# A change to a kernel

A Trainium2 kernel in Tile. Each change is traced through the code before it is run; then its result is given, and at the end why.

## The inputs

The reference program's inputs, by name, type and shape:

~~~text
L0_attn_hidden_states: float32 [8, 256, 128]
L0_attn_Wq: float32 [256, 128]
L0_attn_Wk: float32 [256, 128]
L0_attn_Wv: float32 [1024, 128]
L0_attn_Wo: float32 [128, 1024]
L0_attn_g_weight: float32 [64]
L0_ffn_gate_w: float32 [2, 128]
L0_ffn_w1: float32 [2, 128, 512]
L0_ffn_b1: float32 [2, 512]
L0_ffn_w2: float32 [2, 512, 128]
L0_ffn_b2: float32 [2, 128]
L0_ffn_sw1: float32 [128, 512]
L0_ffn_sb1: float32 [512]
L0_ffn_sw2: float32 [512, 128]
L0_ffn_sb2: float32 [128]
L1_attn_W_qkv: float32 [128, 384]
L1_attn_W_o: float32 [128, 128]
L1_ffn_Wg: float32 [8, 128]
L1_ffn_W1: float32 [8, 256, 128]
L1_ffn_W2: float32 [8, 256, 128]
L1_ffn_W3: float32 [8, 128, 256]
~~~

## The kernel

This version passes the check below. Parts that the changes do not touch are left out, as marked.

~~~python
import math
from contextlib import ExitStack
import numpy as np
import concourse.bass as bass
import concourse.tile as tile
from concourse import mybir
from concourse.masks import make_identity
from concourse._compat import with_exitstack
F32 = mybir.dt.float32
BF16 = mybir.dt.bfloat16
I32 = mybir.dt.int32
AF = mybir.ActivationFunctionType
ALU = mybir.AluOpType
AX = mybir.AxisListType
P = 128
B, T, D = 8, 256, 128
NT = B * T // P
TG = 4
NG = NT // TG
GW = TG * P
NH = 16
FD = 16
HD = 64
DH = 8
HID = 512
E, F = 8, 256
NFC = E * F // P
SN = 2 * TG + E - 1
SW = D + 2
SC = 3 * P
# ... lines 31 to 34 left out
S_GW, S_WG, S_B1, S_G = 0, 2, 10, 22
C_COS, C_SIN, C_M2, C_M4, C_TRI, C_TWO, C_SEL, C_ONE, C_LOW, C_FULL, C_TILE, C_DEST, C_END = 0, 256, 512, 514, 518, 582, 614, 742, 746, 748, 752, 767, 775
# ... lines 37 to 83 left out
):
# ... lines 85 to 87 left out
    cpool = ctx.enter_context(tc.tile_pool(name="const", bufs=1))
    xpool = ctx.enter_context(tc.tile_pool(name="x", bufs=6))
    gpool = ctx.enter_context(tc.tile_pool(name="group", bufs=2))
    hpool = ctx.enter_context(tc.tile_pool(name="hidden", bufs=4))
    spool = ctx.enter_context(tc.tile_pool(name="stat", bufs=4))
# ... lines 93 to 95 left out
    wpool = layer0.enter_context(tc.tile_pool(name="work", bufs=3))
    lpool = layer0.enter_context(tc.tile_pool(name="layer0", bufs=2))
# ... lines 98 to 102 left out
    def bank(name):
        f = turns.pop(0)
        turns.append(f)
        return f(name)
# ... lines 107 to 122 left out
    cst = load(consts, C_END, "cst", nc.gpsimd)
    wv_sb = load(wv, 1024, "wv", nc.scalar, lpool)
    sml = load(small, 23, "sml", nc.gpsimd)
    wo_raw = hpool.tile([P, 8 * D], F32, tag="hid", name="wo_raw")
    nc.scalar.dma_start(wo_raw, wo)
    xs = {0: load_x(0)}
    for g in range(1, NG):
        xts[g] = load_xt(g)
        xs[g] = load_x(g)
    w1_sb = load(w1, 3 * HID, "w1", nc.sync, w0pool)
    w2_sb = load(w2, 3 * HID, "w2", nc.sync, w0pool)
    b2_sb = load(b2, D, "b2", nc.gpsimd)
# ... lines 135 to 137 left out
    ident = cpool.tile([P, P], F32, tag="ident", name="ident")
# ... lines 139 to 142 left out
        t = wpool.tile([P, SC], F32, tag="at", name=name)
# ... lines 144 to 163 left out
    before = cpool.tile([P, P], BF16, tag="before", name="before")
# ... lines 165 to 176 left out
    slots = [
        dram.tile([SN * P, SW], F32, tag=f"slots{g}", name=f"slots{g}") for g in range(NG)
    ]
    answers = [
        dram.tile([2 * GW, D], F32, tag=f"answers{g}", name=f"answers{g}") for g in range(NG)
    ]
    empty = cpool.tile([P, SW], F32, tag="empty", name="empty")
    nc.gpsimd.memset(empty, 0.0)
    nc.gpsimd.memset(empty[:, D + 1 : D + 2], 1e6)
    for t in slots:
        nc.sync.dma_start(
            t.rearrange("(t p) w -> p t w", p=P),
            empty.unsqueeze(1).broadcast_to([P, SN, SW]),
# ... lines 190 to 197 left out
    wo_sb = lpool.tile([P, 8, D], F32, tag="wo", name="wo_sb", bufs=1)
    nc.vector.tensor_scalar_mul(
        wo_sb.rearrange("p c d -> p (c d)"), wo_raw, sml[:, S_G : S_G + 1]
    )
# ... lines 202 to 214 stand in the diff
            nc.tensor.transpose(pt[:, t * P : (t + 1) * P], src[:, t, :], ident)
        if dst is None:
            dst = gpool.tile([P, GW], F32, tag="xT", name=f"xT_{name}")
        if eng is nc.scalar:
            nc.scalar.copy(dst, pt)
        else:
# ... lines 221 to 238 stand in the diff
                mv[:, t, 0:1],
                rs[:, t : t + 1],
                ALU.subtract,
                ALU.mult,
            )
        return y
    SQ_SCALE = 0.25 * math.sqrt(0.5)
    def attention0():
        two = cst[:, C_TWO : C_TWO + 32]
        sel = cst[:, C_SEL : C_SEL + P]
        xsum = spool.tile([P, B], F32, tag="xsum", name="xsum", bufs=1)
        vsum = spool.tile([P, 8, B], F32, tag="vsum", name="vsum", bufs=1)
# ... lines 251 to 256 left out
        def project(g):
            xT = xts[g]
            qTs[g] = lpool.tile([P, 2, GW], F32, tag="qT", name=f"qT_{g}")
            kTs[g] = gpool.tile([P, 4, GW], F32, tag="kT", name=f"kT_{g}")
            vs[g] = [
                hpool.tile([P, 2, NH * HD], F32, tag="hid", name=f"v_{g}_{s}") for s in range(2)
            ]
            def queries(f):
                pq = bank(f"pq_{g}_{f}")
                nc.tensor.matmul(
                    pq, wqk_sb[:, f * P : (f + 1) * P], xT, start=True, stop=True
                )
                nc.scalar.copy(qTs[g][:, f, :], pq)
            def keys(f):
                pk = bank(f"pk_{g}_{f}")
                nc.tensor.matmul(
                    pk, wqk_sb[:, (2 + f) * P : (3 + f) * P], xT, start=True, stop=True
                )
                for j in range(2):
                    nc.vector.tensor_scalar_mul(
                        kTs[g][:, 2 * f + j, :], pk, cst[:, C_M2 + j : C_M2 + j + 1]
                    )
            def values(t, hf):
                pv = bank(f"pv_{g}_{t}_{hf}")
                w = slice(hf * 512, (hf + 1) * 512)
                nc.tensor.matmul(
                    pv, xT[:, t * P : (t + 1) * P], wv_sb[:, w], start=True, stop=True
                )
                nc.scalar.copy(vs[g][t // 2][:, t % 2, w], pv)
            out = []
            for hf in range(2):
                out += [(queries, hf), (keys, hf), (values, 0, hf), (values, 1, hf)]
            out += [(values, t, hf) for hf in range(2) for t in (2, 3)]
            return out
        def sums():
            for g in range(NG):
# ... lines 293 to 310 left out
        def scores(n):
            b, f, j = n // 4, n // 2 % 2, n % 2
            g, c = b // 2, (b % 2) * T
            qT, kT = qTs[g], kTs[g]
            ps = ps_q.tile([P, 4, 512], F32, tag="q", name=f"s_{n}")
# ... lines 316 to 332 left out
            at = wpool.tile([P, 4, SC], F32, tag="at", name=f"at_{n}")
# ... lines 334 to 343 left out
        def attend0(n):
            b, s = n // 4, n % 4
            at, v = ats.pop(n), vs[b // 2][b % 2]
# ... lines 347 to 380 left out
        def norms(b):
# ... lines 382 to 388 left out
            sd = spool.tile([P, 16, 2], F32, tag="sdr", name=f"sdr_{b}")
            nc.scalar.activation(
# ... lines 391 to 393 left out
                bias=eps_rms,
                scale=1.0 / HD,
# ... lines 396 to 398 left out
            rs = lpool.tile([P, 512], F32, tag="rs", name=f"rs_{b}", bufs=1)
            nc.vector.transpose(rs, rt)
            rs0[b] = rs
        def spread(b):
            rows = dram.tile([2, 4, 512], F32, tag="norms", name=f"nr_{b}", bufs=2)
            t = lpool.tile([P, 4, 512], F32, tag="bc", name=f"bc_{b}")
            for j in range(2):
                nc.sync.dma_start(rows[j], rs0[b][j:P:32, :])
            for j in range(2):
                nc.sync.dma_start(
                    t[j * HD : (j + 1) * HD], rows[j : j + 1].broadcast_to([HD, 4, 512])
                )
            for s in range(4):
                rs0[b, s] = t[:, s, :]
        def scaled(b, s):
            if b == B - 1:
                pb = bank(f"pbc_{b}{s}")
                r = slice(32 * s, 32 * s + 32)
                nc.tensor.matmul(pb, sel[r, :], rs0[b][r, :], start=True, stop=True)
            else:
                pb = rs0[b, s]
            yn = ys.pop(4 * b + s)
            nc.vector.tensor_mul(yn, yn, pb)
            ys[b, s] = yn.rearrange("p (c t) -> p c t", c=2)
        def outputs(b, q):
            g, t = b // 2, 2 * (b % 2) + q
            if q == 0:
                pys[b] = bank(f"po_{b}")
# ... lines 427 to 435 left out
            if t == 0:
                rs0["r", g] = gpool.tile([P, TG, D], F32, tag="r", name=f"r0_{g}")
            r = rs0["r", g]
            nc.vector.tensor_add(r[:, t, :], po, xs[g][:, t, :])
            if t == TG - 1:
                xs[g] = layernorm(r, f"a{g}")
        def drain():
            t = [hpool.tile([P, 4, GW], F32, tag="hid", name=f"f0_{i}") for i in range(2)]
            at = {"x0T": t[0][:, 0, :], "x1T": t[0][:, 1, :]}
            ring = [t[0][:, 2, :], t[0][:, 3, :], t[1][:, 0, :], t[1][:, 1, :]]
            used, ps = {"hq": 0, "ps": 0}, []
            def buf(name, _):
                if name in at:
                    return at[name]
                used["hq"] += 1
                return ring[used["hq"] % 4]
            def pbank(_):
                if not ps:
# ... lines 454 to 460 stand in the diff
            f(*a)
        sums()
# ... lines 463 to 474 stand in the diff
            if n == n_steps - 2:
                first0 = drain()
                work += first0[:1]
            if n == n_steps - 1:
                work += first0[1:2]
            if n == n_steps:
                work += first0[2:]
            for b in range(B):
                k = n - 5 - 4 * b
                if k == 0:
                    norms(b)
                    if b < B - 1:
                        spread(b)
                if b < B - 1:
# ... lines 489 to 492 left out
                            scaled(b, s)
                else:
                    if k in (1, 2):
                        scaled(b, 2 * k - 2)
# ... lines 497 to 503 stand in the diff
        def split():
            pd = bank(f"pd_{g}")
            nc.tensor.matmul(pd, gdiff, got["x"], start=True, stop=True)
            got[0] = buf("x0T", g)
            nc.vector.scalar_tensor_tensor(
                got[0], pd, 0.0, got["x"], ALU.is_ge, ALU.mult
            )
            got[1] = buf("x1T", g)
            nc.gpsimd.tensor_sub(got[1], got["x"], got[0])
        def up(n):
            k = (8 + n) % 12
            ph = pbank(f"ph_{g}_{n}")
            nc.tensor.matmul(
                ph,
                w1_sb[:, k * P : (k + 1) * P],
                got[("x", 0, 1)[n // 4]],
                start=True,
                stop=True,
# ... lines 522 to 528 stand in the diff
        def down(n):
            k = (8 + n) % 12
            if n == 0:
                got["o"] = obank(f"pf_{g}")
            nc.tensor.matmul(
                got["o"],
                w2_sb[:, k * P : (k + 1) * P],
                hq.pop(n),
# ... lines 537 to 539 left out
        def back():
            got["y"] = buf("hq", f"{g}_y")
            nc.scalar.activation(got["y"], got["o"], AF.Identity, bias=b2col)
        def ended():
            pt = pbank(f"pb_{g}")
# ... lines 545 to 566 stand in the diff
            [P, GW], F32, tag=name, name=f"{name}_{g}", bufs=3 if name == "hq" else 1
        )
    def o_bank(name):
        return ps_o.tile([P, 512], F32, tag="o", name=name)
# ... lines 571 to 573 left out
        return ps_q.tile([P, 2, 512], F32, tag="q", name=name)[:, 0, :]
    def mid_done():
        nonlocal mpool
        mid_pools.close()
# ... lines 578 to 587 stand in the diff
            lpool.tile([P, 2, P], F32, tag=f"mx{i}", name=f"mx{i}", bufs=1) for i in range(2)
        ]
        for t in maxima:
            nc.gpsimd.memset(t, 0.0)
        vaug = []
        for i in range(2):
            t = lpool.tile([P, TG, NH, 32], F32, tag=f"vaug{i}", name=f"vaug{i}", bufs=1)
            nc.gpsimd.memset(t, 1.0)
            vaug.append(t)
        rows = [slice(32 * i, 32 * i + 32) for i in range(4)]
        def pairs(name):
            return [
                ps_q.tile([P, 2, 512], F32, tag="q", name=f"{name}_{h}") for h in range(2)
            ]
        def inputs(g):
            rot = {}
            def turn():
                rot["x"] = transposed(xs[g], f"b{g}", nc.scalar)
                qT = lpool.tile([P, 2, GW], F32, tag="rq", name=f"rq_{g}")
# ... lines 607 to 613 stand in the diff
                    pq, w[:, n * P : (n + 1) * P], rot["x"], start=True, stop=True
                )
                t = lpool.tile([P, 2, T], F32, tag="part", name=f"part_{g}_{n}{part}")
                nc.vector.scalar_tensor_tensor(
# ... lines 618 to 620 left out
                    cst[:, tab : tab + T].unsqueeze(1).broadcast_to([P, 2, T]),
                    ALU.mult,
                    ALU.mult,
                )
                rot[n, part] = t
                if part == 1:
                    full = lpool.tile([P, GW], F32, tag="rk", name=f"rk_{g}_{n}", bufs=1)
# ... lines 628 to 645 stand in the diff
                    nc.tensor.matmul(
                        pv[:, t * P : (t + 1) * P],
                        rot["x"][:, t * P : (t + 1) * P],
                        wqkv_sb[:, 2 * P : 3 * P],
                        start=True,
                        stop=True,
                    )
                nc.scalar.copy(
# ... lines 654 to 665 stand in the diff
            ps = pairs(f"sa_{b}{part}")
            js = slice(0, 4) if part == 0 else slice(2 * part - 2, 2 * part)
            n_low = (3, 2, 1)[part]
            q = slice(c, c + P) if part == 0 else slice(c + P, c + T)
            k = slice(c, c + P) if part == 0 else slice(c, c + T)
            for i, r in enumerate(rows):
                o = ps[i // 2][:, i % 2, :]
                nc.tensor.matmul(
                    o.rearrange("p (j k) -> p j k", j=js.stop - js.start)[:, :n_low, :],
                    qT[r, 0, q],
                    kT[r, js.start : js.start + n_low, k],
# ... lines 677 to 679 left out
            for i, r in enumerate(rows):
                if part == 1:
                    break
                o = ps[i // 2][:, i % 2, :]
                nc.tensor.matmul(
                    o.rearrange("p (j k) -> p j k", j=js.stop - js.start)[:, n_low, :],
                    qT[r, 1, q],
                    kT[r, 3, k],
# ... lines 688 to 690 left out
            for i in range(4):
                o = ps[i // 2][:, i % 2, :]
# ... lines 693 to 703 left out
            for h in range(2):
                nc.vector.tensor_reduce(
                    mx[:, 2 * h : 2 * h + 2, 3 * js.start : 3 * js.stop - 2 : 3],
                    ps[h].rearrange("p i (j k) -> p i j k", j=js.stop - js.start),
# ... lines 708 to 711 left out
        def turn_maxima(b):
            pt = bank(f"pmx_{b}")
            for q in range(2):
                nc.tensor.transpose(pt[:, q * P : (q + 1) * P], maxima[b % 2][:, q, :], ident)
            qT, c = state[b // 2][0], (b % 2) * T
            qms[b] = lpool.tile([P, 2, T], F32, tag="qm", name=f"qm_{b}")
            for j, rows_free in enumerate((low, high)):
# ... lines 719 to 726 left out
        def weights(b, part):
            kT = state[b // 2][1]
            c = (b % 2) * T
            ps = pairs(f"sb_{b}{part}")
# ... lines 731 to 760 left out
        def attend1(b, j):
# ... lines 762 to 779 left out
            if jj == 1:
                nc.scalar.copy(ysb[b][:, 2 * jp : 2 * jp + 2, :], pa)
        def turned(b, q):
            pt = bank(f"pyt_{b}{q}")
            for j in range(4):
                nc.tensor.transpose(
                    pt[:, j * P : (j + 1) * P], ysb[b][:, j, q * P : (q + 1) * P], ident
                )
            heads = pt.rearrange("p (n r) -> p n r", r=32)
            den = spool.tile([P, NH, 1], F32, tag="den", name=f"den_{b}{q}")
            nc.vector.reciprocal(den, heads[:, :, DH : DH + 1])
            if q == 0:
                aug[b] = lpool.tile([P, 2, D], F32, tag="y1", name=f"y1_{b}")
            nc.vector.tensor_mul(
                aug[b][:, q, :].rearrange("p (n d) -> p n d", d=DH),
                heads[:, :, 0:DH],
                den.broadcast_to([P, NH, DH]),
            )
        def back1(b):
            y = aug.pop(b)
            pt = bank(f"pyu_{b}")
            for q in range(2):
                nc.tensor.transpose(pt[:, q * P : (q + 1) * P], y[:, q, :], ident)
            yTs[b] = lpool.tile([P, T], F32, tag="y1T", name=f"y1T_{b}")
            nc.scalar.copy(yTs[b], pt[:, :T])
        def ended1(b):
            g, s = b // 2, b % 2
            yT = yTs.pop(b)
            po = bank(f"pz_{b}")
# ... lines 809 to 816 left out
            if s == 0:
                rs[g] = gpool.tile([P, TG, D], F32, tag="r", name=f"r2_{g}")
            nc.vector.tensor_add(
                rs[g][:, 2 * s : 2 * s + 2, :],
                po[:, : 2 * P].rearrange("p (q d) -> p q d", q=2),
# ... lines 822 to 845 stand in the diff
                    out=slots[g],
                    out_offset=bass.IndirectOffsetOnAxis(
                        ap=slot_is[g][:, t, r : r + 1], axis=0
                    ),
                    in_=pay[r][:, t, :],
                    in_offset=None,
# ... lines 852 to 872 stand in the diff
            if s == LATE:
                turns.extend([a_bank, q_bank, q_bank])
            if 0 <= b < B:
                if k == 0:
                    turn_maxima(b)
            if k % 2 == 0 and 0 <= b + 1 < B:
                largest(b + 1, k // 2)
            if k % 2 == 1 and 0 <= b < B:
                weights(b, k // 2)
            for f, *a in fixed.pop(s, ()):
# ... lines 883 to 892 stand in the diff
                n = 6
            for _ in range(min(n, len(queue))):
                f, *a = queue.pop(0)
                if f is not None:
                    f(*a)
# ... lines 898 to 911 stand in the diff
                nc.tensor.matmul(
                    pg[:, E * t : E * (t + 1)],
                    got["xT"][:, t * P : (t + 1) * P],
                    sml[:, S_WG : S_WG + E],
# ... lines 916 to 926 stand in the diff
        other = s.unsqueeze(2).broadcast_to(shape)
        own = s.unsqueeze(3).broadcast_to(shape)
        gt = spool.tile(shape, F32, tag="gt", name=f"gt_{g}", bufs=1)
        nc.vector.tensor_tensor(gt, other, own, ALU.is_gt)
        ge = spool.tile(shape, F32, tag="ge", name=f"ge_{g}", bufs=1)
        nc.vector.tensor_tensor(ge, other, own, ALU.is_ge)
        ge_f = ge.rearrange("p t a b -> p t (a b)")
        nc.vector.tensor_mul(
            ge_f,
            ge_f,
            cst[:, C_TRI : C_TRI + E * E].unsqueeze(1).broadcast_to([P, TG, E * E]),
        )
# ... lines 939 to 944 stand in the diff
        ex = spool.tile([P, TG, E], F32, tag="ex", name=f"ex_{g}")
        nc.scalar.activation(ex, s, AF.Exp)
        num = spool.tile([P, TG, E], F32, tag="num", name=f"num_{g}")
        nc.vector.scalar_tensor_tensor(num, rank, 2.0, ex, ALU.is_lt, ALU.mult)
        den = spool.tile([P, TG, 1], F32, tag="gden", name=f"gden_{g}")
        nc.vector.tensor_reduce(den, num, AX.X, ALU.add)
        rec = spool.tile([P, TG, 1], F32, tag="grec", name=f"grec_{g}")
# ... lines 952 to 963 stand in the diff
            nc.vector.tensor_reduce(pay[n][:, :, D : D + 1], w[:, :, n, :], AX.X, ALU.add)
# ... lines 965 to 972 stand in the diff
        nc.tensor.matmul(
            pc[:, : E * (n + 1)],
            before,
            chosen.rearrange("p t e -> p (t e)"),
# ... lines 977 to 979 left out
        for t in range(n):
            nc.tensor.matmul(
                pcv[:, t + 1 :, :],
                ones_bf,
                chosen[:, t : t + 1, :].broadcast_to([P, n - t, E]),
# ... lines 985 to 990 stand in the diff
        nc.vector.tensor_tensor(
            q,
            cnt[:, n, :].unsqueeze(2).broadcast_to([P, E, n]),
            cst[:, C_FULL : C_FULL + n].unsqueeze(1).broadcast_to([P, E, n]),
            ALU.is_gt,
        )
        tiles = spool.tile([P, E], F32, tag="tiles", name=f"tiles_{g}", bufs=1)
        nc.vector.tensor_reduce(tiles, q, AX.X, ALU.add)
        w = spool.tile([P, E, E], F32, tag="cw", name=f"cw_{g}", bufs=1)
        nc.vector.tensor_tensor(
            w,
            tiles.unsqueeze(1).broadcast_to([P, E, E]),
            cst[:, C_TRI : C_TRI + E * E].rearrange("p (a b) -> p a b", a=E),
            ALU.mult,
        )
        base = spool.tile([P, E], F32, tag="base", name=f"base_{g}", bufs=1)
        nc.vector.tensor_reduce(base, w, AX.X, ALU.add)
        place = spool.tile([P, n, E], F32, tag="place", name=f"place_{g}", bufs=1)
        nc.vector.scalar_tensor_tensor(
            place,
            base.unsqueeze(1).broadcast_to([P, n, E]),
            float(P),
            cnt[:, 0:n, :],
            ALU.mult,
            ALU.add,
        )
        pick2 = spool.tile([P, n, 2, E], F32, tag="pick2", name=f"pick2_{g}", bufs=1)
        nc.vector.tensor_tensor(
            pick2, ranked, place.unsqueeze(2).broadcast_to([P, n, 2, E]), ALU.mult
        )
        slot = spool.tile([P, n, 2], F32, tag="slot", name=f"slot_{g}", bufs=1)
        nc.vector.tensor_reduce(slot, pick2, AX.X, ALU.add)
        slot_i = spool.tile([P, n, 2], I32, tag="slot_i", name=f"slot_i_{g}", bufs=2)
        nc.vector.tensor_copy(slot_i, slot)
        nc.vector.tensor_add(base, base, tiles)
        u = spool.tile([P, SN, E], F32, tag="cu", name=f"cu_{g}", bufs=1)
        nc.vector.tensor_tensor(
            u,
            base.unsqueeze(1).broadcast_to([P, SN, E]),
            cst[:, C_TILE : C_TILE + SN].unsqueeze(2).broadcast_to([P, SN, E]),
            ALU.is_le,
        )
        nets = spool.tile([P, SN], F32, tag="nets", name=f"nets_{g}", bufs=1)
        nc.vector.tensor_reduce(nets, u, AX.X, ALU.add)
        nets_i = spool.tile([P, SN], I32, tag="nets_i", name=f"nets_i_{g}", bufs=3)
        nc.vector.tensor_scalar_min(nets_i, nets, float(E - 1))
        return slot_i, nets_i
# ... lines 1038 to 1044 stand in the diff
        def fetch(c):
            k = min(TG, SN - c * TG)
            xg[c] = mpool.tile([P, TG, SW], F32, tag="xg", name=f"xg_{g}{c}", bufs=3)
            nc.sync.dma_start(
                xg[c][:, :k, :],
                slots[g][c * GW : c * GW + k * P, :].rearrange("(t p) w -> p t w", p=P),
            )
        def turn_in(c):
            k = min(TG, SN - c * TG)
            pt = bank(f"px_{g}{c}")
# ... lines 1055 to 1061 stand in the diff
            nc.gpsimd.tensor_copy(di[c][:, :k], xg[c][:, :k, D + 1])
            if c + 2 < n_chunks:
                fetch(c + 2)
        def up(i):
            net[i] = nc.values_load(
                nets_i[0:1, i : i + 1],
# ... lines 1068 to 1070 left out
                skip_runtime_bounds_check_because="a count of at most 8, and no more than 7",
            )
            ph = bank(f"pg_{g}{i}")
            nc.tensor.matmul(
                ph,
                xT[i // TG][:, (i % TG) * P : (i % TG + 1) * P],
                e12_sb[:, bass.ds(net[i], 1), :].rearrange("p e f -> p (e f)"),
# ... lines 1078 to 1098 stand in the diff
            )
        def down(m):
            k = min(2, SN - 2 * m)
            po = bank(f"pd1_{g}{m}")
            yg = mpool.tile([P, 2, D], F32, tag="yg", name=f"yg_{g}{m}", bufs=3)
            for a in range(k):
                i = 2 * m + a
                for c in range(2):
                    nc.tensor.matmul(
                        po[:, a * P : (a + 1) * P],
                        hT[m][:, 2 * a + c, :],
                        e3_sb[:, bass.ds(net[i], 1), c * D : (c + 1) * D].rearrange(
                            "p e d -> p (e d)"
                        ),
                        start=(c == 0),
                        stop=(c == 1),
                    )
            for a in range(k):
# ... lines 1117 to 1123 stand in the diff
                        yg[:, a, :], po[:, a * P : (a + 1) * P], AF.Copy, scale=gt
                    )
                j = nc.gpsimd.indirect_dma_start(
                    out=answers[g],
                    out_offset=bass.IndirectOffsetOnAxis(ap=di[c][:, t : t + 1], axis=0),
                    in_=yg[:, a, :],
                    in_offset=None,
                    bounds_check=2 * GW - 1,
# ... lines 1132 to 1168 stand in the diff
        tc.manual_schedule(engines={mybir.EngineType.PE}),
    ):
        attention0()
    early.close()
    mid_pools = ExitStack()
    route = ctx.enter_context(tc.tile_pool(name="route", bufs=3, reuse_waits="tile"))
    e12_sb = load(e12, 2 * E * F, "e12", nc.sync, route).rearrange("p (e f) -> p e f", e=E)
    e3_sb = load(e3, E * F, "e3", nc.sync, route).rearrange("p (e d) -> p e d", e=E)
    lpool = ctx.enter_context(tc.tile_pool(name="layer1", bufs=2, reuse_waits="tile"))
    midpool = mid_pools.enter_context(tc.tile_pool(name="mid", bufs=1, side="right", reuse_waits="tile"))
    ps_q = ctx.enter_context(tc.tile_pool(name="ps_q", bufs=2, space=bass.MemoryType.PSUM, reuse_waits="tile"))
    ps_a = ctx.enter_context(tc.tile_pool(name="ps_a", bufs=1, space=bass.MemoryType.PSUM, reuse_waits="tile"))
# ... lines 1181 to 1187 stand in the diff
    "x",
    "xt",
    "wqk",
    "wv",
# ... lines 1192 to 1203 left out
def laid_out(i):
# ... lines 1205 to 1213 left out
    return {
        "x": i["L0_attn_hidden_states"].reshape(B * T, D),
        "wqk": np.concatenate([i["L0_attn_Wq"].T, i["L0_attn_Wk"].T], 1),
        "xt": i["L0_attn_hidden_states"].reshape(B * T, D).T,
        "wv": i["L0_attn_Wv"].reshape(NH, HD, D)[HEADS].reshape(NH * HD, D).T,
        "wo": chunks(i["L0_attn_Wo"].T.reshape(NH, HD, D)[HEADS].reshape(NH * HD, D), 8),
# ... lines 1220 to 1230 left out
        "w2": chunks(w2.reshape(12 * P, D), 12),
        "wqkv": np.concatenate([qkv[:, order], qkv[:, 2 * D :]], 1),
        "wsw": qkv[:, order].reshape(D, 2 * NH, 2, DH // 2)[:, :, ::-1].reshape(D, 2 * D),
        "wo1": i["L1_attn_W_o"].reshape(4, 4, DH, D).transpose(1, 0, 2, 3).reshape(D, D),
        "e12": np.concatenate([i["L1_ffn_W1"], i["L1_ffn_W2"]], 1).reshape(2 * E * F, D).T,
        "e3": chunks(i["L1_ffn_W3"].transpose(0, 2, 1).reshape(E * F, D), NFC),
        "consts": shape_constants(),
    }
def kernel(**inputs):
# ... lines 1240 to 1244 left out
    for name in _ORDER:
        a = np.ascontiguousarray(given[name])
        arrays[f"in_{name}"] = a
        args.append(
            nc.dram_tensor(
# ... lines 1250 to 1252 left out
    args.append(nc.dram_tensor("out_0", (B * T, D), F32, kind="ExternalOutput").ap())
# ... lines 1254 to 1257 left out
~~~

## The check

Each version is built for the chip and then run in the instruction-level simulator with its race detector on. The run must end, and the outputs must be finite and agree with the reference within bounds. A version can fail by a data race, a semaphore race, a deadlock, NaN or inf, wrong values, a read of memory that it has not written, or a refusal by the build. The simulator fills memory that was never written with NaN and refuses most reads of bytes that still belong to an earlier tile. Tile gives a tile its slot at its first write; tiles of one tag take their slots in the order in which the code first writes them, while other ready work may be reordered; a deadlock over slots is found when the kernel is built.

## Change 1, to the kernel above

~~~diff
--- before.py
+++ after.py
@@ -202,13 +202,14 @@
     ones3 = cpool.tile([3, 1], F32, tag="ones3", name="ones3")
     nc.gpsimd.memset(ones3, 1.0)
     b2col = cpool.tile([P, 1], F32, tag="b2col", name="b2col")
-    pb = bank("pb")
-    nc.tensor.matmul(pb[:, 0:1], b2_sb, ones3, start=True, stop=True)
-    nc.vector.tensor_copy(b2col, pb[:, 0:1])
     gcol = cpool.tile([P, 1], F32, tag="gcol", name="gcol")
-    nc.vector.tensor_sub(gcol, sml[:, S_GW : S_GW + 1], sml[:, S_GW + 1 : S_GW + 2])
     gdiff = cpool.tile([P, P], F32, tag="gdiff", name="gdiff")
-    nc.vector.tensor_copy(gdiff, gcol.broadcast_to([P, P]))
+    def network_constants():
+        pb = bank("pb")
+        nc.tensor.matmul(pb[:, 0:1], b2_sb, ones3, start=True, stop=True)
+        nc.vector.tensor_copy(b2col, pb[:, 0:1])
+        nc.vector.tensor_sub(gcol, sml[:, S_GW : S_GW + 1], sml[:, S_GW + 1 : S_GW + 2])
+        nc.vector.tensor_copy(gdiff, gcol.broadcast_to([P, P]))
     def transposed(src, name, eng, pbank=None, dst=None):
         pt = (pbank or bank)(f"pt_{name}")
         for t in range(TG):
@@ -221,18 +222,25 @@
             nc.vector.tensor_copy(dst, pt)
         return dst
     def layernorm(r, name, y=None):
-        mv = spool.tile([P, TG, 2], F32, tag="mv", name=f"mv_{name}")
-        for t in range(TG):
+        return scaled_rows(r, name, spreads(r, name), y)
+    def spreads(r, name):
+        n = r.shape[1]
+        mv = spool.tile([P, n, 2], F32, tag="mv", name=f"mv_{name}")
+        for t in range(n):
             st = spool.tile([P, 6], F32, tag="bn", name=f"bn_{name}_{t}")
             nc.vector.bn_stats(st, r[:, t, :])
             nc.vector.bn_aggr(mv[:, t, :], st)
-        sd = spool.tile([P, TG], F32, tag="sd", name=f"sd_{name}")
+        sd = spool.tile([P, n], F32, tag="sd", name=f"sd_{name}")
         nc.scalar.activation(sd, mv[:, :, 1], AF.Sqrt, bias=eps_ln)
-        rs = spool.tile([P, TG], F32, tag="rs", name=f"rs_{name}")
+        rs = spool.tile([P, n], F32, tag="rs", name=f"rs_{name}")
         nc.vector.reciprocal(rs, sd)
+        return mv, rs
+    def scaled_rows(r, name, spread, y=None):
+        mv, rs = spread
+        n = r.shape[1]
         if y is None:
-            y = xpool.tile([P, TG, D], F32, tag="x", name=f"x_{name}")
-        for t in range(TG):
+            y = xpool.tile([P, n, D], F32, tag="x", name=f"x_{name}")
+        for t in range(n):
             nc.vector.tensor_scalar(
                 y[:, t, :],
                 r[:, t, :],
@@ -454,7 +462,7 @@
                     ps.append(ps_q.tile([P, 4, 512], F32, tag="q", name="pf0"))
                 used["ps"] += 1
                 return ps[0][:, used["ps"] % 3, :]
-            return ffn0(0, buf, pbank, lambda _: ps[0][:, 3, :])
+            return ffn0(0, buf, pbank, lambda _: ps[0][:, 3, :], lambda n: n % 2)
         n_steps = 4 * B
         work = project(0)
         for f, *a in work[:4]:
@@ -463,12 +471,14 @@
         work = work[4:]
         for n in range(n_steps + 8):
             if n < n_steps:
-                if n % 8 == 2 and n // 8 + 1 < NG:
+                if n % 8 == 4 and n // 8 + 1 < NG:
                     work += project(n // 8 + 1)
                 scores(n)
             if 1 <= n <= n_steps:
                 attend0(n - 1)
-            for _ in range(2 if n < n_steps else 7):
+            if n == 12:
+                network_constants()
+            for _ in range((2, 2, 1, 1)[n % 4] if n < n_steps else 7):
                 if work:
                     f, *a = work.pop(0)
                     f(*a)
@@ -497,7 +507,7 @@
                         scaled(b, 2 * k - 1)
                     if k in (2, 3):
                         outputs(b, k - 2)
-    def ffn0(g, buf, pbank, obank):
+    def ffn0(g, buf, pbank, obank, even):
         got, hq = {}, {}
         def turn():
             got["x"] = transposed(xs[g], f"f{g}", nc.scalar)
@@ -522,7 +532,7 @@
             )
             h = hq[n] = buf("hq", f"{g}_{n}")
             bias = sml[:, S_B1 + k : S_B1 + k + 1]
-            if n % 3 < 2:
+            if even(n):
                 nc.scalar.activation(h, ph, AF.Relu, bias=bias)
             else:
                 nc.vector.tensor_scalar(h, ph, bias, 0.0, ALU.add, ALU.max)
@@ -545,22 +555,24 @@
             for t in range(TG):
                 w = slice(t * P, (t + 1) * P)
                 nc.tensor.transpose(pt[:, w], got["y"][:, w], ident)
-            r = gpool.tile([P, TG, D], F32, tag="r", name=f"r1_{g}")
+            r = got["r"] = gpool.tile([P, TG, D], F32, tag="r", name=f"r1_{g}")
             nc.vector.tensor_add(r, pt.rearrange("p (t d) -> p t d", t=TG), xs[g])
-            xs[g] = layernorm(r, f"f{g}")
-        out = [(turn,), (split,), (up, 0)]
-        for n in range(1, 12):
-            out += [(up, n), (down, n - 1)]
-        return out + [(down, 11), (back,), (ended,)]
+            got["s"] = spreads(r, f"f{g}")
+        def normed():
+            xs[g] = scaled_rows(got["r"], f"f{g}", got["s"])
+        out = [(turn,), (split,), (up, 0), (up, 1)]
+        for n in range(2, 12):
+            out += [(up, n), (down, n - 2)]
+        return out + [(down, 10), (down, 11), (back,), (ended,), (normed,)]
     def in_line(lists):
-        out = lists[0][:2]
+        out = lists[0][:4]
         for i, pieces in enumerate(lists):
-            body, after = pieces[2:-1], lists[i + 1] if i + 1 < len(lists) else None
-            if i:
-                body = body[1:]
-            if after:
-                body = body[:-3] + after[0:1] + body[-3:] + after[1:3]
-            out += body + pieces[-1:]
+            body, ends = pieces[4:-2], pieces[-2:]
+            if i + 1 < len(lists):
+                after = lists[i + 1]
+                body = body[:-4] + after[0:1] + body[-4:] + after[1:3]
+                ends = ends[:1] + after[3:4] + ends[1:]
+            out += body + ends
         return out
     def mid(name, g):
         return midpool.tile(
@@ -578,10 +590,13 @@
         first.close()
         mpool = ctx.enter_context(tc.tile_pool(name="layer2", bufs=2, side="right", reuse_waits="tile"))
         turns.append(o_bank)
+    slot, later = [0], None
     def second_half():
         fixed, queue = {}, []
-        def at(slot, *piece):
-            fixed.setdefault(slot, []).append(piece)
+        def at(s, *piece):
+            fixed.setdefault(s, []).append(piece)
+        nonlocal later
+        later = at
         qms, prs, aug, ysb, yTs, pas, state, rs = {}, {}, {}, {}, {}, {}, {}, {}
         low, high = cst[:, C_LOW : C_LOW + 1], cst[:, C_LOW + 1 : C_LOW + 2]
         maxima = [
@@ -607,7 +622,6 @@
                 kT = gpool.tile([P, 4, GW], F32, tag="kT", name=f"kr_{g}")
                 state[g] = qT, kT, vaug[g % 2]
             def rotated(n, part):
-                qT, kT, _ = state[g]
                 w, tab = ((wqkv_sb, C_COS), (wsw_sb, C_SIN))[part]
                 pq = bank(f"pr_{g}_{n}_{part}")
                 nc.tensor.matmul(
@@ -628,18 +642,21 @@
                     nc.gpsimd.tensor_add(
                         full.rearrange("p (s t) -> p s t", s=2), rot[n, 0], rot[n, 1]
                     )
-                    if n == 0:
-                        for j, rows_kept in enumerate((high, low)):
-                            nc.scalar.activation(qT[:, j, :], full, AF.Copy, scale=rows_kept)
-                    else:
-                        for j in range(4):
-                            nc.scalar.activation(
-                                kT[:, j, :],
-                                full,
-                                AF.Identity,
-                                scale=cst[:, C_M4 + j : C_M4 + j + 1],
-                                bias=cst[:, C_ONE + j : C_ONE + j + 1],
-                            )
+                    rot[n] = full
+            def masked(n):
+                qT, kT, _ = state[g]
+                if n == 0:
+                    for j, rows_kept in enumerate((high, low)):
+                        nc.scalar.activation(qT[:, j, :], rot[0], AF.Copy, scale=rows_kept)
+                else:
+                    for j in range(4):
+                        nc.scalar.activation(
+                            kT[:, j, :],
+                            rot[1],
+                            AF.Identity,
+                            scale=cst[:, C_M4 + j : C_M4 + j + 1],
+                            bias=cst[:, C_ONE + j : C_ONE + j + 1],
+                        )
             def values():
                 pv = bank(f"pw_{g}")
                 for t in range(TG):
@@ -654,12 +671,13 @@
                     vaug[g % 2][:, :, :, 0:DH].rearrange("p t h d -> p (t h) d"),
                     pv.rearrange("p (n d) -> p n d", d=DH),
                 )
-            s = 12 * g - 10
+            s = 12 * g - 12
             at(s, turn)
             for n in range(2):
-                at(s + 1 + n, rotated, 1 - n, 0)
-                at(s + 1 + n, rotated, 1 - n, 1)
-            at(s + 3, values)
+                at(s + 1 + 2 * n, rotated, 1 - n, 0)
+                at(s + 1 + 2 * n, rotated, 1 - n, 1)
+                at(s + 2 + 2 * n, masked, 1 - n)
+            at(s + 2, values)
         def largest(b, part):
             qT, kT, _ = state[b // 2]
             c = (b % 2) * T
@@ -822,24 +840,25 @@
                 xs[g][:, 2 * s : 2 * s + 2, :],
             )
             if s == 1:
-                pay = [
-                    route.tile([P, TG, SW], F32, tag=f"pay{r}", name=f"pay{g}{r}")
-                    for r in range(2)
-                ]
-                xs[g] = layernorm(rs[g], f"b{g}", pay[0][:, :, 0:D])
-                nc.scalar.copy(pay[1][:, :, 0:D], xs[g])
-                routed(g, pay, 6 * (b + 2) + 2)
-        nets, slot_is, lists = {}, {}, {}
+                at(6 * (b + 2) + 4, normed1, g, spreads(rs[g], f"b{g}"))
+        def normed1(g, spread):
+            pay = [
+                route.tile([P, TG, SW], F32, tag=f"pay{r}", name=f"pay{g}{r}") for r in range(2)
+            ]
+            xs[g] = scaled_rows(rs[g], f"b{g}", spread, pay[0][:, :, 0:D])
+            nc.scalar.copy(pay[1][:, :, 0:D], xs[g])
+            routed(g, pay, 12 * g + 22)
+        nets, slot_is = {}, {}
         def routed(g, pay, s):
-            turn, scores, count = gates(g, xs[g], pay)
-            def counted():
-                slot_is[g], nets[g] = count()
-            at(s + 2, turn)
-            at(s + 3, scores)
-            at(s + 5, counted)
+            turn, scores, chances, count, places = gates(g, xs[g], pay)
+            def placed():
+                slot_is[g], nets[g] = places()
+            late = g == NG - 1
+            for i, piece in zip((1, 2, 3, 4, 5) if late else (2, 3, 4, 5, 7), (turn, scores, count, placed, chances)):
+                at(s + i, piece)
             for t in range(TG):
-                at(s + 7 + t, sent, g, pay, t)
-            at(s + 11, begun, g)
+                at(s + (6 + t // 2 if late else 8 + t), sent, g, pay, t)
+            at(s + (9 if late else 12), begun, g)
         def sent(g, pay, t):
             for r in range(2):
                 i = nc.gpsimd.indirect_dma_start(
@@ -852,21 +871,23 @@
                 )
                 apart(i, f"slots{g}")
         def begun(g):
-            pieces = networks(g, nets[g], lists.pop(g - 1, []))
+            pieces = networks(g, nets[g])
             i = max(len(queue) - 8, 0)
             queue[i:i] = pieces[:2]
             queue.extend(pieces[2:] if i else [(None,)] * 4 + pieces[2:])
-            lists[g] = joined(g)
         for g in range(NG):
             inputs(g)
         for b in range(B):
             at(6 * (b + 1) + 5, turned, b, 0)
             at(6 * (b + 1) + 5, turned, b, 1)
-            at(6 * (b + 2) + 1, back1, b)
-            at(6 * (b + 2) + 2, ended1, b)
-        queue += in_line([ffn0(g, mid, bank, o_bank) for g in range(1, NG)])
-        s = -12
+            at(6 * (b + 2) + 2, back1, b)
+            at(6 * (b + 2) + 3, ended1, b)
+        queue += in_line(
+            [ffn0(g, mid, bank, o_bank, lambda _: slot[0] % 2 == 0) for g in range(1, NG)]
+        )
+        s = -14
         while s < 6 * B or fixed or queue:
+            slot[0] = s
             b, k = s // 6, s % 6
             if s == FREE:
                 mid_done()
@@ -883,10 +904,10 @@
                 f(*a)
             n, left = 0, len(queue)
             if s < FREE and left:
-                ends = [i for i, f in enumerate(queue) if f[0].__name__ == "ended"]
-                n = -(-(ends[0] + 1) // (12 * (NG - len(ends)) - 11 - s))
+                ends = [i for i, f in enumerate(queue) if f[0].__name__ == "normed"]
+                n = -(-(ends[0] + 1) // (12 * (NG - len(ends)) - 13 - s))
             elif s < LATE:
-                n = 2
+                n = 2 - s % 2
             elif s < LAST:
                 n = -(-left // (LAST - s))
             else:
@@ -898,14 +919,11 @@
             if 1 <= k <= 4 and 0 <= b - 1 < B:
                 attend1(b - 1, k - 1)
             s += 1
-        for pieces in lists.pop(NG - 1):
-            for f, *a in pieces:
-                f(*a)
     def gates(g, x3, pay):
         got = {}
         def turn():
             dst = route.tile([P, GW], F32, tag="gT", name=f"gT_{g}", bufs=1)
-            got["xT"] = transposed(x3, f"g{g}", nc.vector, dst=dst)
+            got["xT"] = transposed(x3, f"g{g}", nc.scalar, dst=dst)
         def scores():
             pg = bank(f"pe_{g}")
             for t in range(TG):
@@ -916,11 +934,17 @@
                     start=True,
                     stop=True,
                 )
-            got["chosen"], got["ranked"] = chances(g, pg, pay)
+            got["ranks"] = ranks(g, pg)
         def count():
-            return places(g, got["chosen"], got["ranked"])
-        return turn, scores, count
-    def chances(g, pg, pay):
+            got["counts"] = counts(g, got["ranks"][2])
+        return (
+            turn,
+            scores,
+            lambda: chances(g, *got["ranks"], pay),
+            count,
+            lambda: places(g, got["counts"], got["ranks"][3]),
+        )
+    def ranks(g, pg):
         s = spool.tile([P, TG, E], F32, tag="gs", name=f"gs_{g}")
         nc.vector.tensor_copy(s.rearrange("p t e -> p (t e)"), pg[:, : E * TG])
         shape = [P, TG, E, E]
@@ -939,6 +963,14 @@
         nc.vector.tensor_max(gt, gt, ge)
         rank = spool.tile([P, TG, E], F32, tag="rank", name=f"rank_{g}")
         nc.vector.tensor_reduce(rank, gt, AX.X, ALU.add)
+        chosen = route.tile([P, TG + 1, E], BF16, tag="chosen", name=f"chosen_{g}")
+        nc.gpsimd.memset(chosen[:, TG, :], 0.0)
+        nc.vector.tensor_single_scalar(chosen[:, 0:TG, :], rank, 2.0, op=ALU.is_lt)
+        ranked = route.tile([P, TG, 2, E], F32, tag="ranked", name=f"ranked_{g}")
+        for n in range(2):
+            nc.vector.tensor_single_scalar(ranked[:, :, n, :], rank, float(n), op=ALU.is_equal)
+        return s, rank, chosen, ranked
+    def chances(g, s, rank, chosen, ranked, pay):
         top = spool.tile([P, TG, 1], F32, tag="top", name=f"top_{g}")
         nc.vector.tensor_reduce(top, s, AX.X, ALU.max)
         nc.vector.tensor_sub(s, s, top.broadcast_to([P, TG, E]))
@@ -952,12 +984,6 @@
         nc.vector.reciprocal(rec, den)
         gt = spool.tile([P, TG, E], F32, tag="gate", name=f"gate_{g}")
         nc.vector.tensor_mul(gt, num, rec.broadcast_to([P, TG, E]))
-        chosen = route.tile([P, TG + 1, E], BF16, tag="chosen", name=f"chosen_{g}")
-        nc.gpsimd.memset(chosen[:, TG, :], 0.0)
-        nc.vector.tensor_single_scalar(chosen[:, 0:TG, :], rank, 2.0, op=ALU.is_lt)
-        ranked = route.tile([P, TG, 2, E], F32, tag="ranked", name=f"ranked_{g}")
-        for n in range(2):
-            nc.vector.tensor_single_scalar(ranked[:, :, n, :], rank, float(n), op=ALU.is_equal)
         w = spool.tile([P, TG, 2, E], F32, tag="gw", name=f"gw_{g}")
         nc.vector.tensor_mul(w, ranked, gt.unsqueeze(2).broadcast_to([P, TG, 2, E]))
         for n in range(2):
@@ -965,8 +991,7 @@
             nc.vector.tensor_copy(
                 pay[n][:, :, D + 1], cst[:, C_DEST + n : C_DEST + 2 * TG : 2]
             )
-        return chosen, ranked
-    def places(g, chosen, ranked):
+    def counts(g, chosen):
         n = TG
         pc = bank(f"pc1_{g}")
         pcv = pc[:, : E * (n + 1)].rearrange("p (t e) -> p t e", e=E)
@@ -985,6 +1010,9 @@
                 start=False,
                 stop=(t == n - 1),
             )
+        return pcv
+    def places(g, pcv, ranked):
+        n = TG
         cnt = spool.tile([P, n + 1, E], F32, tag="cnt", name=f"cnt_{g}", bufs=1)
         nc.vector.tensor_copy(cnt, pcv)
         q = spool.tile([P, E, n], F32, tag="cq", name=f"cq_{g}", bufs=1)
@@ -1038,7 +1066,7 @@
     def apart(i, group):
         tc.declare_no_dep(i.ins, group=group, reason="each row is written once")
         tc.add_to_no_dep_group(group, i.ins)
-    def networks(g, nets_i, beside):
+    def networks(g, nets_i):
         xg, xT, h, hT, di, gs, net = {}, {}, {}, {}, {}, {}, {}
         n_chunks = -(-SN // TG)
         n_pairs = -(-SN // 2)
@@ -1055,7 +1083,10 @@
             for t in range(k):
                 nc.tensor.transpose(pt[:, t * P : (t + 1) * P], xg[c][:, t, 0:D], ident)
             xT[c] = mpool.tile([P, GW], F32, tag="xTs", name=f"xTs_{g}{c}")
-            nc.vector.tensor_copy(xT[c][:, : k * P], pt[:, : k * P])
+            if slot[0] % 2 == 0 and slot[0] < LATE:
+                nc.scalar.copy(xT[c][:, : k * P], pt[:, : k * P])
+            else:
+                nc.vector.tensor_copy(xT[c][:, : k * P], pt[:, : k * P])
             gs[c] = spool.tile([P, TG], F32, tag="gs4", name=f"gs4_{g}{c}")
             nc.gpsimd.tensor_copy(gs[c][:, :k], xg[c][:, :k, D])
             di[c] = spool.tile([P, TG], I32, tag="di", name=f"di_{g}{c}")
@@ -1078,21 +1109,24 @@
                 start=True,
                 stop=True,
             )
-            if i % 2 == 0:
-                h[i // 2] = mpool.tile([P, 2, F], F32, tag="hg", name=f"hg_{g}{i}")
+            h[i] = mpool.tile([P, F], F32, tag="hg", name=f"hg_{g}{i}", bufs=4)
             sl = mpool.tile([P, F], F32, tag="sl", name=f"sg_{g}{i}")
-            nc.scalar.activation(sl, ph[:, 0:F], AF.Tanh, scale=0.5)
-            nc.vector.scalar_tensor_tensor(sl, sl, 1.0, ph[:, 0:F], ALU.add, ALU.mult)
-            nc.vector.scalar_tensor_tensor(
-                h[i // 2][:, i % 2, :], sl, 0.5, ph[:, F : 2 * F], ALU.mult, ALU.mult
-            )
+            if slot[0] < LATE:
+                nc.scalar.activation(sl, ph[:, 0:F], AF.Tanh, scale=0.5)
+                nc.vector.scalar_tensor_tensor(sl, sl, 1.0, ph[:, 0:F], ALU.add, ALU.mult)
+                nc.vector.scalar_tensor_tensor(
+                    h[i], sl, 0.5, ph[:, F : 2 * F], ALU.mult, ALU.mult
+                )
+            else:
+                nc.scalar.activation(sl, ph[:, 0:F], AF.Silu)
+                nc.vector.tensor_mul(h[i], ph[:, F : 2 * F], sl)
         def turn(m):
             k = min(2, SN - 2 * m)
             pt = bank(f"pt_{g}{m}")
             for a in range(k):
                 for c in range(2):
                     w = slice((2 * a + c) * P, (2 * a + c + 1) * P)
-                    nc.tensor.transpose(pt[:, w], h[m][:, a, c * P : (c + 1) * P], ident)
+                    nc.tensor.transpose(pt[:, w], h[2 * m + a][:, c * P : (c + 1) * P], ident)
             hT[m] = mpool.tile([P, 4, P], F32, tag="hT", name=f"hT_{g}{m}")
             nc.scalar.copy(
                 hT[m][:, : 2 * k].rearrange("p a q -> p (a q)"), pt[:, : 2 * k * P]
@@ -1117,7 +1151,7 @@
                 i = 2 * m + a
                 c, t = i // TG, i % TG
                 gt = gs[c][:, t : t + 1]
-                if a == 0:
+                if a == 0 and slot[0] >= LATE:
                     nc.vector.tensor_scalar_mul(yg[:, a, :], po[:, a * P : (a + 1) * P], gt)
                 else:
                     nc.scalar.activation(
@@ -1132,37 +1166,55 @@
                     oob_is_err=False,
                 )
                 apart(j, f"answers{g}")
+            if m == n_pairs - 1:
+                joined(g)
         out = [(fetch, 0), (fetch, 1), (turn_in, 0)]
         for m in range(n_pairs + 2):
             for i in (2 * m, 2 * m + 1):
                 if i < SN:
                     out.append((up, i))
-            if m % 2 == 0 and m // 2 + 1 < n_chunks:
-                out.append((turn_in, m // 2 + 1))
+                if i == 2 * m and m % 2 == 0 and m // 2 + 1 < n_chunks:
+                    out.append((turn_in, m // 2 + 1))
             if 0 <= m - 1 < n_pairs:
                 out.append((turn, m - 1))
             if m - 2 >= 0:
                 out.append((down, m - 2))
-            if m > 0 and beside:
-                out += beside.pop(0)
         return out
     def joined(g):
         got = {}
         def fetched():
-            got["y"] = mpool.tile([P, TG, 2, D], F32, tag="yb", name=f"yb_{g}", bufs=1)
+            y = got["y"] = mpool.tile([P, TG, 2, D], F32, tag="yb", name=f"yb_{g}", bufs=1)
+            a = answers[g].rearrange("(t p r) d -> p t r d", t=TG, r=2)
+            if g < NG - 1:
+                nc.sync.dma_start(y, a)
+            else:
+                for t in range(TG):
+                    nc.sync.dma_start(y[:, t], a[:, t])
+        def added(ts):
+            r, y = got["y"][:, ts, 0, :], got["y"][:, ts, 1, :]
+            nc.vector.tensor_add(r, r, y)
+            nc.vector.tensor_add(r, r, xs[g][:, ts, :])
+        def spread(ts):
+            got["s", ts.start] = spreads(got["y"][:, ts, 0, :], f"o{g}{ts.start}")
+        def stored(ts):
+            y = scaled_rows(
+                got["y"][:, ts, 0, :], f"o{g}", got["s", ts.start], got["y"][:, ts, 1, :]
+            )
             nc.sync.dma_start(
-                got["y"], answers[g].rearrange("(t p r) d -> p t r d", t=TG, r=2)
-            )
-        def added():
-            r, y = got["y"][:, :, 0, :], got["y"][:, :, 1, :]
-            nc.vector.tensor_add(r, r, y)
-            nc.vector.tensor_add(r, r, xs[g])
-        def stored():
-            y = layernorm(got["y"][:, :, 0, :], f"o{g}", got["y"][:, :, 1, :])
-            nc.sync.dma_start(
-                out[g * GW : (g + 1) * GW, :].rearrange("(t p) d -> p t d", p=P), y
-            )
-        return [[(fetched,)], [], [], [(added,)], [(stored,)]]
+                out[g * GW + ts.start * P : g * GW + ts.stop * P, :].rearrange(
+                    "(t p) d -> p t d", p=P
+                ),
+                y,
+            )
+        s = slot[0] + 3 - slot[0] % 2
+        later(s, fetched)
+        if g < NG - 1:
+            for i, f in enumerate((added, spread, stored)):
+                later(s + 2 + 2 * i, f, slice(0, TG))
+        else:
+            for h in range(2):
+                for f in (added, spread, stored):
+                    later(s + 1, f, slice(2 * h, 2 * h + 2))
     with (
         layer0,
         tc.tile_pool(name="ps_q", bufs=1, space=bass.MemoryType.PSUM) as ps_q,
@@ -1181,7 +1233,7 @@
     ps_m = ctx.enter_context(tc.tile_pool(name="ps_m", bufs=2, space=bass.MemoryType.PSUM, reuse_waits="tile"))
     ps_o = ctx.enter_context(tc.tile_pool(name="ps_o", bufs=1, space=bass.MemoryType.PSUM, reuse_waits="tile"))
     mpool = None
-    FREE, LATE, LAST = 26, 6 * (B + 1), 6 * (B + 1) + 14
+    FREE, LATE, LAST = 24, 6 * (B + 1), 6 * (B + 1) + 14
     with tc.manual_schedule(engines={mybir.EngineType.PE}):
         second_half()
 _ORDER = [
~~~

### Trace

1. The diff in order.
- `network_constants()` now defers `b2col`, `gcol` and `gdiff` to n == 12. It uses one PSUM bank, "pb".
- `layernorm` splits into `spreads` and `scaled_rows`, with tags mv, sd, rs and x and a row count taken from `r.shape[1]`.
- In layer 0, `project` is appended at n % 8 == 4 and pops go 2, 2, 1, 1.
- `ffn0` runs `up` two ahead of `down`, and `normed` is split off. `in_line` is rebuilt to match.
- In `inputs`, `masked` leaves `rotated` (tag rk), the start becomes `12 * g - 12`, and `values` moves to `s + 2`.
- `normed1` and `routed` get new slots. The gates split into ranks, counts, places and chances; `pcv` (PSUM) now passes from one slot to a later one.
- `networks`: `h[i]` is [P, F] with bufs=4, there is a Silu branch, `turn_in` moves between ups, and `joined` schedules itself through `later`.
- The start slot becomes -14 and FREE becomes 24.

2. Are the constants written before they are read? `gdiff` is first read by `split` of group 0, appended at n = 31. `b2col` is first read by `back`, after n = 32. `network_constants()` runs at n = 12, ahead of both.

3. Does the slower pop rate in layer 0 leave a projection unwritten? Each project list holds 12 pieces. For group 0, four run first; then n=0 pops pieces 4 and 5, n=1 pops 6 and 7, n=2 pops 8, n=3 pops 9, and n=4 pops 10 and 11. `project(1)` is appended at n=4, with pieces 0 and 1 popped at n=5, 2 at n=6 and 3 at n=7. `scores(8)` needs queries 0 and keys 0, which are done. `scores(10)` needs pieces 4 and 5, popped at n=8. `attend0(8)`, called at n=9, has values (0,0) and (1,0). For b=3, pieces 8 and 9 come at n=10 and 11, and `attend0(12)` runs at n=13. The pattern repeats every eight steps, and the last project list ends at n=28. Nothing is read early.

4. Group 0's network in `drain`: the list has 4 + 20 + 5 = 29 pieces. One is popped at n=30, one at n=31, and 27 at seven per step, so all finish before n=39. With two ups ahead, three h buffers are live in a ring of four. `up` first asks for `pf0` at n=32, after `scores(31)`.

5. Can the pacing divide by zero? For group g the divisor is `12*g - 13 - s`. At s = 12g-14 it is 1, so everything through `normed` is popped and the next slot looks at g+1. `turn` for g runs at 12g-12, after `xs[g]` is set. Group 3 ends at s = 22, below FREE = 24.

6. `masked` and tag rk (bufs=1): `rotated(1)` at s+1, `masked(1)` at s+2, `rotated(0)` at s+3, `masked(0)` at s+4 = 12g-8. The second `full` is written after the first is read. `largest(2g, 0)` runs at 12g-6, after both masks.

7. `values` at `s + 2` = 12g-10. It writes `vaug[g % 2][:, :, :, 0:DH]`, one of only two persistent tiles, and `vaug` is not reallocated per group. Who still needs the old contents, those of group g-2? The loop ends each slot with `if 1 <= k <= 4 and 0 <= b - 1 < B: attend1(b - 1, k - 1)`, and `turned(b)` stands at 6*(b+1)+5, so attention for batch b is evaluated at slots 6(b+1)+1 to 6(b+1)+4.

8. By hand for g = 2, which shares `vaug[0]` with g = 0. Group 0 holds batches 0 and 1. `attend1(1, 0..3)` runs at slots 13, 14, 15 and 16. The new `values` of group 2 is at 12*2 - 10 = 14, and fixed pieces run before `attend1` within a slot. The order is therefore `attend1(1,0)` at 13, overwrite at 14, then `attend1(1,1)`, `attend1(1,2)` and `attend1(1,3)` on group 2's values. The old placement was s+3 with s = 12g-10, hence slot 17, after slot 16.

9. Could a line make this harmless? The body of `attend1` is left out, but `state[g] = qT, kT, vaug[g % 2]` hands out the same tile object to both groups, and the only printed writer of the value columns is this copy. Tile orders accesses in traced order: the reads at 14 to 16 become reads after the new write. There is no race, only the wrong contents. Group 3 does the same to `vaug[1]` at slot 26, while `attend1(3, 1..3)` sits at 26 to 28. Groups 0 and 1 have no predecessor. The softmax weights of batches 1 and 3 then multiply values from batches of groups 2 and 3.

10. `pcv` held across one slot: the cnt copy on VectorE needs only the count matmuls and the `cnt` slot, whose older readers are earlier VectorE work. A later PE tile in that bank waits for a copy that can run, so no cycle appears.

11. `pay0` has bufs=3 and `pay0_3` is first written at slot 58. By count, `joined(0)` is called at slot 57 and its `added` is traced at 61. `added` needs the fetch and net 0's answers, both free of PE work after 57, so that ready work can run ahead of the waiting write. This also closes.

12. `h` with bufs=4: before `turn(m-1)`, tiles 2m-2 to 2m+1 are live, exactly four. `xTs` has two live chunks, and `gs4` and `di` three of four. In the late order for g=3, `placed` is at 62, `chances` at 63, `sent` at 64 and 65, `begun` at 67; each field of `pay` is written before it is sent.

13. Weighing: the early overwrite of `vaug` is certain in traced order and yields finite numbers from the wrong batches. These pass into the residual, the routing and the output for batches 1 and 3. No build refusal, deadlock or unwritten read was found before it. The forecast is wrong values.

Verdict before the run: it gives wrong values (chance of passing: 6 in 100).

### Result

The version deadlocked.

~~~text
DeadlockException: Deadlock detected!
Tile yb_3_5522 (needed by I-5523, InstDMACopy from kernel.py::1192) is waiting for a slot of tag 'yb' of pool 'layer2' (bufs=1); all of that tag's slots are held by yb_2_5520.
If the tiles on a line above must be live at the same time, raise bufs= for their tag or give some of them another tag.
  line 1306, in kernel: with tile.TileContext(nc) as tc:
~~~

## Trying a fix

`yb_3` waits for the only `yb` slot, held by `yb_2`. At slot 67 `begun(3)` queues its network behind the six remaining pieces of group 2, and `LAST - s` is 1, so one slot pops all 47. Both `joined` calls therefore compute `s = 69`. Group 3's `spread` falls at 70, group 2's at 73. Tag `mv` keeps that order: group 2's `mv` waits for group 3's, which needs `yb_3`, which needs `yb_2` released. The new `s = slot[0] + 3 - slot[0] % 2` set this off. A repair must place each join after the previous one's `stored`; ordering takes no SBUF, unlike a second buffer. Separately, steps 7 and 8 hold on the slots: `values` returns to 12g-7, as the left-out body of `attend1` likely reads `vaug`.

~~~diff
--- before.py
+++ after.py
@@ -591,5 +591,5 @@
         mpool = ctx.enter_context(tc.tile_pool(name="layer2", bufs=2, side="right", reuse_waits="tile"))
         turns.append(o_bank)
-    slot, later = [0], None
+    slot, later = [0, 0], None
     def second_half():
         fixed, queue = {}, []
@@ -678,5 +678,5 @@
                 at(s + 1 + 2 * n, rotated, 1 - n, 1)
                 at(s + 2 + 2 * n, masked, 1 - n)
-            at(s + 2, values)
+            at(s + 5, values)
         def largest(b, part):
             qT, kT, _ = state[b // 2]
@@ -1207,5 +1207,6 @@
                 y,
             )
-        s = slot[0] + 3 - slot[0] % 2
+        s = max(slot[0] + 3 - slot[0] % 2, slot[1])
+        slot[1] = s + 6
         later(s, fetched)
         if g < NG - 1:
~~~

The joins now start at 59, 65, 71 and 77. A `stored` sharing a slot with the next `fetched` was registered first, so every use of one `yb` tile precedes the next tile's first write, and `mv` follows group order. `values` for group 2 lands at 17, after `attend1(1, 3)` at 16. No buffer grows. The remaining risk is a second slot cycle or numerical fault in left-out lines that the deadlock hid. Chance of passing: 82 in 100.

The patched version passed the check.

The run confirms that the three edits together pass; it proves neither repair alone, shows no wrong values from the earlier `values` slot, and the patched version was not run on a chip. The order through `mv` is recounted from code, not shown by the message, and the read in `attend1` was a guess at left-out lines. The patch cures the fault; with one `yb` slot, group 3's fetch has to wait for group 2's last use in any case. Two points of the try need mending. With `i` at 0, `queue[i:i] = pieces[:2]` puts group 3's two fetch pieces before the six, and only the rest of its network behind them; the count of 47 stands. And "must" is too strict: a second `yb` buffer, or group 3's `spread` traced after group 2's, would also break this cycle.

## Why change 1 failed

Tile's rule decides: tiles of one tag are first written in code order, so a single slot must be freed by work that does not itself wait behind the later group. Formerly `joined(2)` ran beside group 3's network and `joined(3)` after the loop. The message does not name `vaug`. For that persistent tile, Tile follows traced order: a new write must stand after the old contents' last read, as the former slot did if `attend1` is that reader.

On a chip. The build stops while the instructions are being ordered, so no program exists and nothing reaches a chip.

The trace in hindsight. No step ran `joined` for the last two groups. Step 11 followed only `joined(0)`, correctly to 57 and 61, and only for `pay0`. Step 12 reached `begun` "at 67" and stopped, without popping the queue there. Step 13's "No build refusal, deadlock or unwritten read was found" therefore rests on a search that left out the flush, although `n = -(-left // (LAST - s))` and the two `later` branches were printed.

Steps 7 and 8 stand on the printed slots, but the build stopped first, so no run shows the values that step 13 forecast; `attend1`'s body is left out. The patched version no longer has that early overwrite.

Step 4 is one step early, without effect on the outcome: the printed `work += first0[...]` lines stand after the pops, so `turn` is popped at n=31, `split` at n=32, and `up` first asks for `pf0` at n=33. Step 9 overlooks `nc.gpsimd.memset(t, 1.0)`, a second printed writer of the value columns; it runs once, before any group, and changes nothing here.

To carry over. When a change lets work schedule its own follow-ups, work out the slots for any two groups that may be live together, such as the last two when a queue flush starts both at once. For a tag with too few bufs for both, check that no work that frees the earlier tile must wait for the later one, directly or through the order of another tag. The earlier tile's last use need not be traced first, as `pay0` in step 11 shows.
